# A change to a kernel

A Trainium2 kernel in raw Bass. Each change is traced through the code before it is run; then its result is given, and at the end why.

## The inputs

From the reference program:

~~~python
kernel_name = 'mk_conv_seq_d1_conv_nchw512_r2_243efe'
_drawn_inputs = setup_inputs
def setup_inputs(seed: int=0):
    np.random.seed(seed)
    _w = jnp.asarray
    def _rec_inputs():
        import jax
        import jax.numpy as jnp
        _gk = jax.random.key(seed)
        x = -9.26e-05 + 0.9999 * jax.random.normal(jax.random.fold_in(_gk, 1), (32, 256, 48, 48), jnp.float32)
        return x
    x = _rec_inputs()
    def _L0_conv_setup():
        import jax, jax.numpy as jnp
        import numpy as np
        G = 32
        EPS = 1e-05
        N_ITER = 10
        def isqrt_newton_schulz(A, num_iters):
            B, dim, _ = A.shape
            normA = jnp.linalg.norm(A.reshape(B, -1), axis=1)[:, None, None]
            Y = A / normA
            I = jnp.eye(dim, dtype=A.dtype)[None]
            Z = jnp.broadcast_to(I, A.shape)
            for _ in range(num_iters):
                T = 0.5 * (3.0 * I - Z @ Y)
                Y = Y @ T
                Z = T @ Z
            return Z / jnp.sqrt(normA)
        key = jax.random.key(seed)
        kx, kw, kb = jax.random.split(key, 3)
        x = jax.random.normal(kx, (32, 256, 48, 48), dtype=jnp.float32)
        weight1 = jnp.eye(G, dtype=jnp.float32)[None] + 0.01 * jax.random.normal(kw, (1, G, G), dtype=jnp.float32)
        bias1 = 0.01 * jax.random.normal(kb, (1, G, 1), dtype=jnp.float32)
        return {'x': x, 'weight1': weight1, 'bias1': bias1}
    _L0_conv_all = _L0_conv_setup()
    _L0_conv_in = {k: v for k, v in _L0_conv_all.items() if k in ('weight1', 'bias1')}
    del _L0_conv_all
    return {'x': x, 'L0_conv_weight1': _L0_conv_in['weight1'], 'L0_conv_bias1': _L0_conv_in['bias1']}
def setup_inputs(seed=0):
    import zlib
    import numpy as np
    out = dict(_drawn_inputs(seed))
    spreads = {}
    factors = {'L0_conv_bias1': 5.583}
    for name, (base, spread) in spreads.items():
        noise = np.random.default_rng([zlib.crc32(name.encode()), seed]).standard_normal(out[name].shape)
        drawn = base * np.exp(spread * noise) if base else spread * noise
        out[name] = jnp.asarray(drawn.astype(out[name].dtype))
    for name, factor in factors.items():
        out[name] = (out[name] * factor).astype(out[name].dtype)
    return out
~~~

## The kernel

This version passes the check below. Lines that stand in the diff are not repeated here, as marked.

~~~python
from contextlib import ExitStack
import concourse.bass as bass
from concourse import mybir
FP32 = mybir.dt.float32
FP32R = mybir.dt.float32r
ALU = mybir.AluOpType
ACT = mybir.ActivationFunctionType
AX = mybir.AxisListType
IMAGES, CHANNELS, PIXELS = 32, 256, 48 * 48
G = 32
P = 128
BLOCKS = P // G
HALVES = CHANNELS // P
# ... lines 14 to 36 stand in the diff
    x_v = x.rearrange("n (h p) a b -> n p h (a b)", h=HALVES)
    out_v = out.rearrange("n (h p) a b -> n p h (a b)", h=HALVES)
    ctx = ExitStack()
    with ctx:
        def sb(name, shape, dt=FP32):
            return ctx.enter_context(nc.sbuf_tensor(name, shape, dt))
        def pb(name, shape):
            return ctx.enter_context(nc.psum_tensor(name, shape, FP32))
        def sem(name):
            return ctx.enter_context(nc.semaphore(name))
        xs = [sb(f"image{i}", [P, HALVES, PIXELS]) for i in range(SLOTS)]
        xt = [sb(f"transposed{i}", [P, PIECE]) for i in range(PIECES)]
        parts = [sb(f"parts{i}", [P, 2, PIECE], FP32R) for i in range(IMAGE_PIECES)]
        junk = sb("junk", [P, SHIFT_PIXELS], mybir.dt.bfloat16)
        eye = sb("eye", [P, P])
        eye_col = sb("eye_col", [P, G])
# ... lines 53 to 81 stand in the diff
        y_ps = pb("y_ps", [P, 2, 2 * BANK])
        chain_ps = pb("chain_ps", [P, BANK])
        shift_ps = pb("shift_ps", [P, BANK])
        consts_in = sem("consts_in")
        loaded = [sem(f"loaded{i}") for i in range(SLOTS)]
        stored = [[sem(f"stored{i}_{h}") for h in range(HALVES)] for i in range(SLOTS)]
        eye_ready = sem("eye_ready")
        setup_pool = sem("setup_pool")
        setup_dve = sem("setup_dve")
        consts_ready = sem("consts_ready")
        summed = sem("summed")
        shift_ready = sem("shift_ready")
        shift_copied = sem("shift_copied")
        centred = sem("centred")
        transposed = sem("transposed")
        high_ready = sem("high_ready")
        low_dve = sem("low_dve")
        low_pool = sem("low_pool")
        cov_done = sem("cov_done")
        cov_read = sem("cov_read")
        stats_ready = sem("stats_ready")
        chain_pe = sem("chain_pe")
        chain_dve = sem("chain_dve")
        chain_act = sem("chain_act")
# ... lines 106 to 127 stand in the diff
                sp.dma_start(w_nat[G * b:G * (b + 1), :], weight[0]).then_inc(consts_in, 16)
                sp.dma_start(b_col[G * b:G * (b + 1), :], bias[0]).then_inc(consts_in, 16)
# ... lines 130 to 136 stand in the diff
                        sp.dma_start(xs[n][:, h, :], x_v[bass.ds(SLOTS * r + SLOTS + n, 1), :, h, :].rearrange("o p s -> p (o s)")).then_inc(loaded[n], 16)
        @block.gpsimd
        def _(pool):
            nc.gpsimd.memset(eye[:], 0.0).then_inc(setup_pool, 1)
            pool.wait_ge(setup_pool, 1)
            nc.gpsimd.affine_select(out=eye[:], in_=eye[:], compare_op=ALU.not_equal, fill=1.0, base=0,
                                    pattern=[[-1, P]], channel_multiplier=1).then_inc(eye_ready, 1)
            def low_parts(n):
                for c in range(IMAGE_PIECES):
                    if c % PIECES < POOL_PIECES:
                        pool.wait_ge(high_ready, IMAGE_PIECES * n + c + 1)
                        nc.gpsimd.tensor_tensor(parts[c][:, 1, :], xt[c % PIECES][:], parts[c][:, 0, :].bitcast(FP32),
                                                ALU.subtract).then_inc(low_pool, 1)
            with pool.Fori(0, IMAGES) as n:
# ... lines 151 to 208 stand in the diff
                    act.wait_ge(stored[n][h], 16 * (IMAGES // SLOTS))
        @block.vector
        def _(dve):
            done = [0]
            def then(ins):
                done[0] += 1
# ... lines 215 to 234 stand in the diff
                     + [low_pool] * POOL_PIECES + [low_dve] * (PIECES - POOL_PIECES))
# ... lines 236 to 274 stand in the diff
                    def link(ins):
                        at[0] += 1
# ... lines 277 to 283 stand in the diff
                                                            op0=ALU.mult, op1=ALU.subtract))
                        link(nc.vector.scalar_tensor_tensor(out=cov[:], in0=neg_cov[:], scalar=-1.0, in1=eps_eye[:],
                                                            op0=ALU.mult, op1=ALU.add))
# ... lines 287 to 293 stand in the diff
                                                            op0=ALU.mult, op1=ALU.add))
# ... lines 295 to 360 stand in the diff
                        nc.tensor.matmul(sums, crossed, mean_col[:], start=False, stop=True)
                        nc.tensor.matmul(chain_ps[rows, C_COV + G:C_COV + G + HALVES], mean_col[:], rests, start=True, stop=True)
                        for h in range(HALVES):
                            ins = nc.tensor.matmul(chain_ps[rows, C_OUTER:C_OUTER + G],
                                                   rests[:, h:h + 1].to_broadcast([P, G]), mean_col[:],
                                                   start=h == 0, stop=h == HALVES - 1)
# ... lines 367 to 442 stand in the diff
    import concourse.bacc as bacc
    from concourse.bass_utils import run_bass_kernel_spmd
    nc = bacc.Bacc("TRN2", target_bir_lowering=False, num_devices=1)
    arrays = {"x": np.ascontiguousarray(x), "weight1": np.ascontiguousarray(L0_conv_weight1),
              "bias1": np.ascontiguousarray(L0_conv_bias1)}
    ins = [nc.dram_tensor(name, a.shape, mybir.dt.from_np(a.dtype), kind="ExternalInput").ap()
           for name, a in arrays.items()]
    out = nc.dram_tensor("y", arrays["x"].shape, FP32, kind="ExternalOutput").ap()
    whiten(nc, *ins, out)
    return run_bass_kernel_spmd(nc, [arrays], core_ids=[0]).results[0]["y"]
~~~

## The check

Each version is built for the chip and then run in the instruction-level simulator with its race detector on. The run must end, and the outputs must be finite and agree with the reference within bounds. A version can fail by a data race, a semaphore race, a deadlock, NaN or inf, wrong values, a read of memory that it has not written, or a refusal by the build. The simulator fills memory that was never written with NaN and refuses most reads of bytes that still belong to an earlier tile.

## Change 1, to the kernel above

~~~diff
--- before.py
+++ after.py
@@ -14,23 +14,25 @@
 SAMPLES = CHANNELS // G * PIXELS
 EPS = 1e-5
 NEWTON = 10
-BATCH = BLOCKS
-BATCHES = IMAGES // BATCH
-SLOTS = 2 * BATCH
+PAIR = 2
+PAIRS = IMAGES // PAIR
+SLOTS = 8
+PERIOD = SLOTS // PAIR
+Q = PAIR * G
 SHIFT_PIXELS = PIXELS // 2
 PIECES = 3
 PIECE = PIXELS // PIECES
 IMAGE_PIECES = HALVES * PIECES
 PIECE_BLOCKS = PIECE // P
 POOL_PIECES = 2
-SHIFT_AT = 3 * PIECE_BLOCKS
+SHIFT_AT = 2
 BANK = 512
 GATHER, NORM, FIRST_NEWTON = 0, 1, 2
 FOLD, SPREAD, OFFSET = FIRST_NEWTON + 2 * NEWTON, FIRST_NEWTON + 2 * NEWTON + 1, FIRST_NEWTON + 2 * NEWTON + 2
 PE_STEPS = OFFSET + 1
 DVE_OPS = [5, 8] + [1, 1] * NEWTON + [5, 2, 1]
 DVE_TOTAL = sum(DVE_OPS)
-C_COV, C_OUTER, C_NORM, C_PRODUCT, C_NEXT, C_SPREAD, C_OFFSET = 0, G + HALVES, 2 * G + HALVES, 0, 2 * P, 0, 2 * P
+C_COV, C_OUTER, C_NORM, C_PRODUCT, C_NEXT, C_SPREAD, C_OFFSET = 0, G + HALVES, 2 * G + HALVES, 0, 2 * Q, 0, 2 * Q
 def dve_after(step):
     return sum(DVE_OPS[:step + 1])
 def whiten(nc, x, weight, bias, out):
@@ -53,29 +55,30 @@
         mean_col = sb("mean_col", [P, G])
         shift_mat = sb("shift_mat", [P, P])
         blocks = sb("blocks", [P, BLOCKS, G])
-        pick = sb("pick", [P, BATCH, BLOCKS, G])
-        eps_eye = sb("eps_eye", [P, G])
-        eye15 = sb("eye15", [P, 2, P])
+        pick = sb("pick", [Q, PAIR, BLOCKS, G])
+        eps_eye = sb("eps_eye", [Q, G])
+        eye15 = sb("eye15", [Q, 2, Q])
         w_nat = sb("w_nat", [P, G])
         w_t = sb("w_t", [P, G])
         b_col = sb("b_col", [P, 1])
         shift_sum = sb("shift_sum", [P, 2])
         shift = sb("shift", [P, 2])
         masked = sb("masked", [P, 2, BLOCKS, G])
-        stats = sb("stats", [P, 2, BATCH, 2 * G + HALVES])
-        gathered = sb("gathered", [P, C_NORM])
-        d_col = sb("d_col", [P, 1])
-        neg_cov = sb("neg_cov", [P, G])
-        cov = sb("cov", [P, G])
-        cov_sq = sb("cov_sq", [P, G])
-        col = sb("col", [P, 12])
-        y_start = sb("y_start", [P, 1, G])
-        yz = sb("yz", [P, 2, P])
-        tu = sb("tu", [P, 2, P])
-        folded = sb("folded", [P, G + 1])
-        apply_w = sb("apply_w", [P, BATCH, BLOCKS, G])
-        d_rep = sb("d_rep", [P, BATCH])
-        y_bias = sb("y_bias", [P, BATCH])
+        stats = sb("stats", [P, 2, PAIR, 2 * G + HALVES])
+        gathered = sb("gathered", [Q, C_NORM])
+        d_col = sb("d_col", [Q, 1])
+        neg_cov = sb("neg_cov", [Q, G])
+        cov = sb("cov", [Q, G])
+        cov_sq = sb("cov_sq", [Q, G])
+        col_all = sb("col", [P, 11])
+        yz_all = sb("yz", [P, 2, Q])
+        tu_all = sb("tu", [P, 2, Q])
+        col, yz, tu = col_all[0:Q, :], yz_all[0:Q], tu_all[0:Q]
+        y_start = sb("y_start", [Q, 1, G])
+        folded = sb("folded", [Q, G + 1])
+        apply_w = sb("apply_w", [P, 2, PAIR, BLOCKS, G])
+        d_rep = sb("d_rep", [P, PAIR])
+        y_bias = sb("y_bias", [P, 2, PAIR])
         credits = sb("credits", [P, 16])
         ROW, N2, ROOT, RECIP, TWICE, HALF_RN, RN, ROOT2, RECIP2, TWICE2, RSQ = (col[:, i:i + 1] for i in range(11))
         cov_ps = pb("cov_ps", [P, 2, BANK])
@@ -106,22 +109,28 @@
         y_done = sem("y_done")
         y_read = sem("y_read")
         block = ctx.enter_context(nc.Block())
-        def phases(eng, phase):
-            phase(0, None, 0, 0, None)
-            with eng.Fori(0, BATCHES // 2 - 1) as r:
-                phase(2 * r + 1, 2 * r, 1, r, r)
-                phase(2 * r + 2, 2 * r + 1, 0, r + 1, r)
-            last = BATCHES // 2 - 1
-            phase(BATCHES - 1, BATCHES - 2, 1, last, last)
-            phase(None, BATCHES - 1, 0, None, last)
+        def exists(r, c):
+            return not isinstance(r, int) or 0 <= c < PAIRS
+        def image(r, c, i):
+            return PAIR * PERIOD * r + PAIR * c + i
+        def slot_of(c, i):
+            return PAIR * (c % PERIOD) + i
+        def later(c, i, d):
+            return c + (i + d) // PAIR, (i + d) % PAIR
         def wait_low(eng, half, o, ahead):
             if o < POOL_PIECES:
                 eng.wait_ge(low_pool, POOL_PIECES * (half + ahead) + o + 1)
             else:
                 eng.wait_ge(low_dve, (PIECES - POOL_PIECES) * (half + ahead) + o - POOL_PIECES + 1)
-        def later(k, i, d):
-            k, i = k + (i + d) // BATCH, (i + d) % BATCH
-            return (k, i) if not isinstance(k, int) or k < BATCHES else None
+        def phases(eng, phase):
+            steady = (PAIRS - 4) // PERIOD
+            for c in range(2):
+                phase(0, c)
+            with eng.Fori(0, steady) as r:
+                for c in range(2, 2 + PERIOD):
+                    phase(r, c)
+            for c in range(2 + PERIOD * steady, PAIRS + 2):
+                phase(0, c)
         @block.sync
         def _(sp):
             for b in range(BLOCKS):
@@ -130,7 +139,7 @@
             for n in range(SLOTS):
                 for h in range(HALVES):
                     sp.dma_start(xs[n][:, h, :], x_v[n, :, h, :]).then_inc(loaded[n], 16)
-            with sp.Fori(0, BATCHES // 2 - 1) as r:
+            with sp.Fori(0, IMAGES // SLOTS - 1) as r:
                 for n in range(SLOTS):
                     for h in range(HALVES):
                         sp.wait_ge(stored[n][h], 16 * r + 16)
@@ -151,58 +160,59 @@
                 low_parts(n)
         @block.scalar
         def _(act):
-            def centre(k, use, parity, i):
-                n = BATCH * k + i
-                slot = xs[BATCH * parity + i]
-                act.wait_ge(loaded[BATCH * parity + i], 32 * use + 32)
-                nc.scalar.activation(junk[:], slot[:, 0, 0:SHIFT_PIXELS], ACT.Identity,
-                                     accum_out=shift_sum[:, i % 2:i % 2 + 1]).then_inc(summed, 1)
-                act.wait_ge(shift_ready, n + 1)
-                nc.scalar.copy(shift[:, i % 2:i % 2 + 1], shift_ps[:, 0:1]).then_inc(shift_copied, 1)
-                act.wait_ge(shift_copied, n + 1 + 1)
+            def sum_shift(r, c, i):
+                n = image(r, c, i)
+                act.wait_ge(loaded[slot_of(c, i)], 32 * (r + c // PERIOD) + 32)
+                nc.scalar.activation(junk[:], xs[slot_of(c, i)][:, 0, 0:SHIFT_PIXELS], ACT.Identity,
+                                     accum_out=shift_sum[:, i:i + 1]).then_inc(summed, 1)
+            def centre(r, c, i, h):
+                n = image(r, c, i)
+                if h == 0:
+                    act.wait_ge(shift_ready, n + 1)
+                    nc.scalar.copy(shift[:, i:i + 1], shift_ps[:, 0:1]).then_inc(shift_copied, 1)
+                    act.wait_ge(shift_copied, n + 1 + 1)
+                slot = xs[slot_of(c, i)]
+                nc.scalar.activation(slot[:, h, :], slot[:, h, :], ACT.Identity, bias=shift[:, i:i + 1],
+                                     accum_out=stats[:, c % 2, i, 2 * G + h:2 * G + h + 1]).then_inc(centred, 1)
+            def output(r, c, i, q):
+                m = IMAGE_PIECES * image(r, c, i) + q
+                h, o = q // PIECES, q % PIECES * PIECE
+                if i == 0 and q == 0:
+                    act.wait_ge(chain_dve, DVE_TOTAL * (PERIOD * r + c) + DVE_TOTAL)
+                act.wait_ge(y_done, m + 1)
+                slot = xs[slot_of(c, i)]
+                nc.scalar.activation(slot[:, h, o:o + PIECE], y_ps[:, q % 2, 0:PIECE], ACT.Identity,
+                                     bias=y_bias[:, c % 2, i:i + 1]).then_inc(y_read, 1)
+                if q % PIECES == PIECES - 1:
+                    act.wait_ge(y_read, m + 1 + 2)
+                    n = image(r, c, i)
+                    dst = out_v[n, :, h, :] if isinstance(n, int) else out_v[bass.ds(n, 1), :, h, :].rearrange("o p s -> p (o s)")
+                    act.dma_start(dst, slot[:, h, :]).then_inc(stored[slot_of(c, i)][h], 16)
+            def roots(r, c):
+                s = PERIOD * r + c
+                act.wait_ge(chain_dve, DVE_TOTAL * s + dve_after(GATHER) + 1)
+                nc.scalar.activation(ROOT, N2, ACT.Sqrt).then_inc(chain_act, 1)
+                act.wait_ge(chain_dve, DVE_TOTAL * s + dve_after(GATHER) + 5)
+                nc.scalar.activation(ROOT2, RN, ACT.Sqrt).then_inc(chain_act, 1)
+            def phase(r, c):
+                for i in range(PAIR):
+                    ahead = later(c, i, 2)
+                    for q in range(IMAGE_PIECES):
+                        if exists(r, c - 2):
+                            output(r, c - 2, i, q)
+                        if q == 0 and i == 0 and exists(r, c - 1):
+                            roots(r, c - 1)
+                        if exists(r, ahead[0]):
+                            if q == 0:
+                                sum_shift(r, *ahead)
+                            elif q == SHIFT_AT:
+                                centre(r, *ahead, 0)
+                            elif q == SHIFT_AT + 2:
+                                centre(r, *ahead, 1)
+            for i in range(PAIR):
+                sum_shift(0, 0, i)
                 for h in range(HALVES):
-                    ins = nc.scalar.activation(slot[:, h, :], slot[:, h, :], ACT.Identity,
-                                               bias=shift[:, i % 2:i % 2 + 1],
-                                               accum_out=stats[:, parity, i, 2 * G + h:2 * G + h + 1])
-                    ins.then_inc(centred, 1)
-            def output(s, parity, i):
-                n = BATCH * s + i
-                slot = xs[BATCH * parity + i]
-                for c in range(IMAGE_PIECES):
-                    h, o = c // PIECES, c % PIECES * PIECE
-                    if i == 0 and c == 0:
-                        act.wait_ge(chain_dve, DVE_TOTAL * s + DVE_TOTAL)
-                    act.wait_ge(y_done, IMAGE_PIECES * n + c + 1)
-                    nc.scalar.activation(slot[:, h, o:o + PIECE], y_ps[:, c % 2, 0:PIECE], ACT.Identity,
-                                         bias=y_bias[:, i:i + 1]).then_inc(y_read, 1)
-                    if c % PIECES == PIECES - 1:
-                        act.wait_ge(y_read, IMAGE_PIECES * n + c + 1 + 2)
-                        act.dma_start(out_at(n, h), slot[:, h, :]).then_inc(stored[BATCH * parity + i][h], 16)
-            def out_at(n, h):
-                if isinstance(n, int):
-                    return out_v[n, :, h, :]
-                return out_v[bass.ds(n, 1), :, h, :].rearrange("o p s -> p (o s)")
-            def phase(k, s, parity, k_use, s_use):
-                if s is not None:
-                    act.wait_ge(chain_dve, DVE_TOTAL * s + dve_after(GATHER) + 1)
-                    nc.scalar.activation(ROOT, N2, ACT.Sqrt).then_inc(chain_act, 1)
-                    act.wait_ge(chain_dve, DVE_TOTAL * s + dve_after(GATHER) + 5)
-                    nc.scalar.activation(ROOT2, RN, ACT.Sqrt).then_inc(chain_act, 1)
-                for i in range(BATCH):
-                    if i >= 2 and s is not None:
-                        output(s, 1 - parity, i - 2)
-                        if i == 3:
-                            output(s, 1 - parity, 2)
-                    following = None if k is None else later(k, i, 2)
-                    if following:
-                        if i < BATCH - 2:
-                            centre(k, k_use, parity, i + 2)
-                        else:
-                            centre(k + 1, k_use + parity, 1 - parity, i + 2 - BATCH)
-                if s is not None:
-                    output(s, 1 - parity, 3)
-            centre(0, 0, 0, 0)
-            centre(0, 0, 0, 1)
+                    centre(0, 0, i, h)
             phases(act, phase)
             for n in range(SLOTS):
                 for h in range(HALVES):
@@ -215,20 +225,21 @@
                 ins.then_inc(setup_dve, 1)
                 dve.wait_ge(setup_dve, done[0])
             dve.wait_ge(eye_ready, 1)
-            then(nc.vector.memset(blocks[:], 0.0))
+            for padded in (col_all, yz_all, tu_all, blocks):
+                then(nc.vector.memset(padded[:], 0.0))
             for b in range(BLOCKS):
                 rows = slice(G * b, G * (b + 1))
                 then(nc.vector.memset(blocks[rows, b, :], 1.0))
                 then(nc.vector.tensor_copy(eye_col[rows, :], eye[rows, rows]))
             then(nc.vector.tensor_scalar(mean_col[:], eye_col[:], 1.0 / SAMPLES, None, ALU.mult))
-            then(nc.vector.tensor_scalar(eps_eye[:], eye_col[:], EPS, None, ALU.mult))
+            then(nc.vector.tensor_scalar(eps_eye[:], eye_col[0:Q, :], EPS, None, ALU.mult))
             for b in range(BLOCKS):
                 then(nc.vector.tensor_scalar(shift_mat[:, G * b:G * (b + 1)], eye_col[:],
                                              -1.0 / (BLOCKS * SHIFT_PIXELS), None, ALU.mult))
-                for i in range(BATCH):
-                    then(nc.vector.tensor_copy(pick[:, i, b, :], eye[:, G * i:G * (i + 1)]))
+                for i in range(PAIR):
+                    then(nc.vector.tensor_copy(pick[:, i, b, :], eye[0:Q, G * i:G * (i + 1)]))
             for m in range(2):
-                then(nc.vector.tensor_scalar(eye15[:, m, :], eye[:], 1.5, None, ALU.mult))
+                then(nc.vector.tensor_scalar(eye15[:, m, :], eye[0:Q, 0:Q], 1.5, None, ALU.mult))
             dve.wait_ge(consts_in, 16 * 2 * BLOCKS)
             then(nc.vector.transpose(w_t[:], w_nat[:]))
             ahead = ([shift_copied, stats_ready] + [cov_read, y_read] * 2 + [cov_done] * IMAGE_PIECES
@@ -236,39 +247,39 @@
             for i, free in enumerate(ahead):
                 nc.vector.memset(credits[:, i:i + 1], 0.0).then_inc(free, 1)
             nc.vector.memset(credits[:, len(ahead):len(ahead) + 1], 0.0).then_inc(consts_ready, 1)
-            def transpose(k, parity, i, c):
-                m = IMAGE_PIECES * (BATCH * k + i) + c
-                h, o = c // PIECES, c % PIECES
-                half = HALVES * (BATCH * k + i) + h
+            def transpose(r, c, i, q):
+                h, o = q // PIECES, q % PIECES
+                half = HALVES * image(r, c, i) + h
                 if o == 0:
                     dve.wait_ge(centred, half + 1)
                 wait_low(dve, half, o, 0)
-                nc.vector.transpose(xt[o][:], xs[BATCH * parity + i][:, h, PIECE * o:PIECE * (o + 1)]).then_inc(transposed, 1)
-            def split(k, i, c):
-                m = IMAGE_PIECES * (BATCH * k + i) + c
-                o = c % PIECES
+                nc.vector.transpose(xt[o][:], xs[slot_of(c, i)][:, h, PIECE * o:PIECE * (o + 1)]).then_inc(transposed, 1)
+            def split(r, c, i, q):
+                m = IMAGE_PIECES * image(r, c, i) + q
+                o = q % PIECES
                 dve.wait_ge(transposed, m + 1)
                 dve.wait_ge(cov_done, m + 1)
-                nc.vector.tensor_copy(parts[c][:, 0, :], xt[o][:]).then_inc(high_ready, 1)
+                nc.vector.tensor_copy(parts[q][:, 0, :], xt[o][:]).then_inc(high_ready, 1)
                 if o >= POOL_PIECES:
                     dve.wait_ge(high_ready, m + 1)
-                    nc.vector.tensor_tensor(parts[c][:, 1, :], xt[o][:], parts[c][:, 0, :].bitcast(FP32),
+                    nc.vector.tensor_tensor(parts[q][:, 1, :], xt[o][:], parts[q][:, 0, :].bitcast(FP32),
                                             ALU.subtract).then_inc(low_dve, 1)
-            def covariance_out(k, parity, i):
-                n = BATCH * k + i
+            def covariance_out(r, c, i):
+                n = image(r, c, i)
                 dve.wait_ge(cov_done, IMAGE_PIECES * (n + 1) + IMAGE_PIECES)
                 dve.wait_ge(stats_ready, n + 1)
-                nc.vector.tensor_tensor(masked[:], cov_ps[:, i % 2, 0:2 * P].rearrange("p (m b g) -> p m b g", m=2, b=BLOCKS),
+                nc.vector.tensor_tensor(masked[:], cov_ps[:, i, 0:2 * P].rearrange("p (m b g) -> p m b g", m=2, b=BLOCKS),
                                         blocks[:].unsqueeze(1).to_broadcast([P, 2, BLOCKS, G]), ALU.mult).then_inc(cov_read, 1)
                 dve.wait_ge(cov_read, n + 1 + 2)
-                nc.vector.tensor_reduce(stats[:, parity, i, 0:2 * G].rearrange("p (m g) -> p m g", m=2),
+                nc.vector.tensor_reduce(stats[:, c % 2, i, 0:2 * G].rearrange("p (m g) -> p m g", m=2),
                                         masked[:].rearrange("p m b g -> p m g b"),
                                         AX.X, ALU.add).then_inc(stats_ready, 1)
-            def diagonal(dst, src, n):
+            def diagonal(dst, src, n, rows, count):
                 return nc.vector.tensor_tensor(
-                    dst, src.unsqueeze(2).to_broadcast([P, n, BLOCKS, G]),
-                    blocks[:].unsqueeze(1).to_broadcast([P, n, BLOCKS, G]), ALU.mult)
-            def chain(s, first, last):
+                    dst, src.unsqueeze(2).to_broadcast([rows, n, count, G]),
+                    blocks[0:rows, 0:count, :].unsqueeze(1).to_broadcast([rows, n, count, G]), ALU.mult)
+            def chain(r, c, first, last):
+                s = PERIOD * r + c
                 for t in range(first, last):
                     at = [dve_after(t - 1) if t else 0]
                     dve.wait_ge(chain_pe, PE_STEPS * s + t + 1)
@@ -277,7 +288,7 @@
                         ins.then_inc(chain_dve, 1)
                         dve.wait_ge(chain_dve, DVE_TOTAL * s + at[0])
                     if t == GATHER:
-                        link(nc.vector.tensor_copy(gathered[:], chain_ps[:, 0:C_NORM]))
+                        link(nc.vector.tensor_copy(gathered[:], chain_ps[0:Q, 0:C_NORM]))
                         link(nc.vector.tensor_tensor(d_col[:], gathered[:, G:G + 1], gathered[:, G + 1:G + 2], ALU.add))
                         link(nc.vector.scalar_tensor_tensor(out=neg_cov[:], in0=gathered[:, C_OUTER:C_OUTER + G],
                                                             scalar=d_col[:, 0:1], in1=gathered[:, 0:G],
@@ -287,7 +298,7 @@
                         link(nc.vector.scalar_tensor_tensor(out=cov_sq[:], in0=cov[:], scalar=1.0, in1=cov[:],
                                                             op0=ALU.mult, op1=ALU.mult, accum_out=ROW))
                     elif t == NORM:
-                        link(nc.vector.tensor_copy(N2, chain_ps[:, C_NORM:C_NORM + 1]))
+                        link(nc.vector.tensor_copy(N2, chain_ps[0:Q, C_NORM:C_NORM + 1]))
                         dve.wait_ge(chain_act, 2 * s + 1)
                         link(nc.vector.reciprocal(RECIP, ROOT))
                         link(nc.vector.scalar_tensor_tensor(out=TWICE, in0=N2, scalar=RECIP, in1=ROOT,
@@ -295,66 +306,70 @@
                         link(nc.vector.reciprocal(HALF_RN, TWICE))
                         link(nc.vector.tensor_scalar(RN, HALF_RN, 2.0, None, ALU.mult))
                         link(nc.vector.tensor_scalar(y_start[:, 0, :], cov[:], RN, None, ALU.mult))
-                        link(diagonal(yz[:, 0:1, :].rearrange("p m (b g) -> p m b g", b=BLOCKS), y_start[:], 1))
-                        link(nc.vector.tensor_copy(yz[:, 1, :], eye[:]))
+                        link(diagonal(yz[:, 0:1, :].rearrange("p m (b g) -> p m b g", b=PAIR), y_start[:], 1, Q, PAIR))
+                        link(nc.vector.tensor_copy(yz[:, 1, :], eye[0:Q, 0:Q]))
                     elif t < FOLD and (t - FIRST_NEWTON) % 2 == 0:
                         link(nc.vector.scalar_tensor_tensor(
-                            out=tu[:], in0=chain_ps[:, C_PRODUCT:C_PRODUCT + 2 * P].rearrange("p (m g) -> p m g", m=2),
+                            out=tu, in0=chain_ps[0:Q, C_PRODUCT:C_PRODUCT + 2 * Q].rearrange("p (m g) -> p m g", m=2),
                             scalar=-0.5, in1=eye15[:], op0=ALU.mult, op1=ALU.add))
                     elif t < FOLD:
-                        link(nc.vector.tensor_copy(yz[:], chain_ps[:, C_NEXT:C_NEXT + 2 * P].rearrange("p (m g) -> p m g", m=2)))
+                        link(nc.vector.tensor_copy(yz, chain_ps[0:Q, C_NEXT:C_NEXT + 2 * Q].rearrange("p (m g) -> p m g", m=2)))
                     elif t == FOLD:
                         dve.wait_ge(chain_act, 2 * s + 2)
                         link(nc.vector.reciprocal(RECIP2, ROOT2))
                         link(nc.vector.scalar_tensor_tensor(out=TWICE2, in0=RN, scalar=RECIP2, in1=ROOT2,
                                                             op0=ALU.mult, op1=ALU.add))
                         link(nc.vector.tensor_scalar(RSQ, TWICE2, 0.5, None, ALU.mult))
-                        link(nc.vector.tensor_scalar(folded[:, 0:G], chain_ps[:, C_PRODUCT:C_PRODUCT + G], RSQ, None, ALU.mult))
+                        link(nc.vector.tensor_scalar(folded[:, 0:G], chain_ps[0:Q, C_PRODUCT:C_PRODUCT + G], RSQ, None, ALU.mult))
                         link(nc.vector.tensor_copy(folded[:, G:G + 1], d_col[:]))
                     elif t == SPREAD:
-                        dve.wait_ge(y_read, BATCH * IMAGE_PIECES * s + 2)
-                        new = chain_ps[:, C_SPREAD:C_SPREAD + BATCH * (G + 1)].rearrange("p (i g) -> p i g", i=BATCH)
-                        link(diagonal(apply_w[:], new[:, :, 0:G], BATCH))
+                        if exists(r, c - 2):
+                            dve.wait_ge(y_read, IMAGE_PIECES * image(r, c - 1, 0) + 2)
+                        new = chain_ps[:, C_SPREAD:C_SPREAD + PAIR * (G + 1)].rearrange("p (i g) -> p i g", i=PAIR)
+                        link(diagonal(apply_w[:, c % 2], new[:, :, 0:G], PAIR, P, BLOCKS))
                         link(nc.vector.tensor_copy(d_rep[:].unsqueeze(2), new[:, :, G:G + 1]))
                     else:
-                        link(nc.vector.tensor_scalar(y_bias[:], chain_ps[:, C_OFFSET:C_OFFSET + BATCH], -1.0,
+                        link(nc.vector.tensor_scalar(y_bias[:, c % 2, :], chain_ps[:, C_OFFSET:C_OFFSET + PAIR], -1.0,
                                                      b_col[:, 0:1], ALU.mult, ALU.add))
-            def phase(k, s, parity, k_use, s_use):
-                for i in range(BATCH):
-                    chained = i < 2 and s is not None
-                    following = None if k is None else later(k, i, 1)
-                    for c in range(IMAGE_PIECES):
-                        step = 2 * (IMAGE_PIECES * i + c)
+            def phase(r, c):
+                for i in range(PAIR):
+                    following = later(c, i, 1)
+                    chained, splits = exists(r, c - 1), exists(r, following[0])
+                    for q in range(IMAGE_PIECES):
+                        step = 2 * (IMAGE_PIECES * i + q)
                         if chained:
-                            chain(s, step, step + 1)
-                        if following:
-                            transpose(following[0], parity if i < BATCH - 1 else 1 - parity, following[1], c)
+                            chain(r, c - 1, step, step + 1)
+                        if splits:
+                            transpose(r, *following, q)
                         if chained:
-                            chain(s, step + 1, step + 2)
-                        if following:
-                            split(following[0], following[1], c)
-                    if k is not None:
-                        covariance_out(k, parity, i)
-                    if i == 1 and s is not None:
-                        chain(s, 4 * IMAGE_PIECES, PE_STEPS)
-            for c in range(IMAGE_PIECES):
-                transpose(0, 0, 0, c)
-                split(0, 0, c)
+                            chain(r, c - 1, step + 1, step + 2)
+                        if splits:
+                            split(r, *following, q)
+                    if exists(r, c):
+                        covariance_out(r, c, i)
+                if chained:
+                    chain(r, c - 1, 2 * PAIR * IMAGE_PIECES, PE_STEPS)
+            for q in range(IMAGE_PIECES):
+                transpose(0, 0, 0, q)
+                split(0, 0, 0, q)
             phases(dve, phase)
         @block.tensor
         def _(pe):
-            def shift_of(k, i):
-                n = BATCH * k + i
+            def shift_of(r, c, i):
+                n = image(r, c, i)
                 pe.wait_ge(summed, n + 1)
                 pe.wait_ge(shift_copied, n + 1)
-                nc.tensor.matmul(shift_ps[:, 0:1], shift_mat[:], shift_sum[:, i % 2:i % 2 + 1],
+                nc.tensor.matmul(shift_ps[:, 0:1], shift_mat[:], shift_sum[:, i:i + 1],
                                  start=True, stop=True).then_inc(shift_ready, 1)
-            def chain(s, parity, t):
+            def chain(r, c, t):
+                s = PERIOD * r + c
                 if t == GATHER:
-                    pe.wait_ge(stats_ready, BATCH * s + BATCH + 1)
-                    for i in range(BATCH):
+                    pe.wait_ge(stats_ready, PAIR * s + PAIR + 1)
+                    if exists(r, c - 1):
+                        pe.wait_ge(chain_dve, DVE_TOTAL * s)
+                    for i in range(PAIR):
                         rows = slice(G * i, G * (i + 1))
-                        squares, crossed, rests = (stats[:, parity, i, G * m:min(G * (m + 1), 2 * G + HALVES)] for m in range(3))
+                        squares, crossed, rests = (stats[:, c % 2, i, G * m:min(G * (m + 1), 2 * G + HALVES)] for m in range(3))
                         sums = chain_ps[rows, C_COV:C_COV + G]
                         nc.tensor.matmul(sums, mean_col[:], squares, start=True, stop=False)
                         nc.tensor.matmul(sums, mean_col[:], crossed, start=False, stop=False)
@@ -367,76 +382,70 @@
                     ins.then_inc(chain_pe, 1)
                     return
                 pe.wait_ge(chain_dve, DVE_TOTAL * s + dve_after(t - 1))
-                y_d, z_d = yz[:, 0, :], yz[:, 1, :]
+                y_d, z_d = yz_all[:, 0, :], yz_all[:, 1, :]
                 if t == NORM:
-                    ins = nc.tensor.matmul(chain_ps[:, C_NORM:C_NORM + 1], blocks[:].rearrange("p b g -> p (b g)"),
-                                           ROW, start=True, stop=True)
+                    ins = nc.tensor.matmul(chain_ps[0:Q, C_NORM:C_NORM + 1], blocks[:, 0:PAIR, :].rearrange("p b g -> p (b g)"),
+                                           col_all[:, 0:1], start=True, stop=True)
                 elif t < FOLD and (t - FIRST_NEWTON) % 2 == 0:
-                    nc.tensor.matmul(chain_ps[:, C_PRODUCT:C_PRODUCT + P], z_d, y_d, start=True, stop=True)
-                    ins = nc.tensor.matmul(chain_ps[:, C_PRODUCT + P:C_PRODUCT + 2 * P], y_d, z_d, start=True, stop=True)
+                    nc.tensor.matmul(chain_ps[0:Q, C_PRODUCT:C_PRODUCT + Q], z_d, y_d, start=True, stop=True)
+                    ins = nc.tensor.matmul(chain_ps[0:Q, C_PRODUCT + Q:C_PRODUCT + 2 * Q], y_d, z_d, start=True, stop=True)
                 elif t < FOLD:
-                    nc.tensor.matmul(chain_ps[:, C_NEXT:C_NEXT + P], y_d, tu[:, 0, :], start=True, stop=True)
-                    ins = nc.tensor.matmul(chain_ps[:, C_NEXT + P:C_NEXT + 2 * P], z_d, tu[:, 1, :], start=True, stop=True)
+                    nc.tensor.matmul(chain_ps[0:Q, C_NEXT:C_NEXT + Q], y_d, tu_all[:, 0, :], start=True, stop=True)
+                    ins = nc.tensor.matmul(chain_ps[0:Q, C_NEXT + Q:C_NEXT + 2 * Q], z_d, tu_all[:, 1, :], start=True, stop=True)
                 elif t == FOLD:
-                    ins = nc.tensor.matmul(chain_ps[:, C_PRODUCT:C_PRODUCT + G], z_d, w_t[:], start=True, stop=True)
+                    ins = nc.tensor.matmul(chain_ps[0:Q, C_PRODUCT:C_PRODUCT + G], z_d, w_t[:], start=True, stop=True)
                 elif t == SPREAD:
-                    for i in range(BATCH):
+                    for i in range(PAIR):
                         at = C_SPREAD + (G + 1) * i
                         ins = nc.tensor.matmul(chain_ps[:, at:at + G + 1], pick[:, i, :, :].rearrange("p b g -> p (b g)"),
                                                folded[:], start=True, stop=True)
                 else:
-                    for i in range(BATCH):
+                    for i in range(PAIR):
                         ins = nc.tensor.matmul(chain_ps[:, C_OFFSET + i:C_OFFSET + i + 1],
-                                               apply_w[:, i, :, :].rearrange("p b g -> p (b g)"), d_rep[:, i:i + 1],
+                                               apply_w[:, c % 2, i, :, :].rearrange("p b g -> p (b g)"), d_rep[:, i:i + 1],
                                                start=True, stop=True)
                 ins.then_inc(chain_pe, 1)
-            def covariance(k, i, s, parity, shift_image):
-                if k is not None:
-                    n = BATCH * k + i
+            def covariance(r, c, i, q):
+                n = image(r, c, i)
+                if q == 0:
                     pe.wait_ge(cov_read, n + 1)
-                for b in range(IMAGE_PIECES * PIECE_BLOCKS):
-                    c, o = b // PIECE_BLOCKS, b % PIECE_BLOCKS * P
-                    if k is not None:
-                        if b % PIECE_BLOCKS == 0:
-                            wait_low(pe, HALVES * n + c // PIECES, c % PIECES, 1)
-                        high, low = (parts[c][:, m, o:o + P] for m in range(2))
-                        first, last = b == 0, b == IMAGE_PIECES * PIECE_BLOCKS - 1
-                        nc.tensor.matmul(cov_ps[:, i % 2, 0:2 * P], high, parts[c][:, :, o:o + P], start=first, stop=False)
-                        ins = nc.tensor.matmul(cov_ps[:, i % 2, 0:P], low, low, start=False, stop=last)
-                        if b % PIECE_BLOCKS == PIECE_BLOCKS - 1:
-                            ins.then_inc(cov_done, 1)
-                    if s is not None and i < 2 and b % 3 == 2:
-                        chain(s, 1 - parity, 12 * i + b // 3)
-                    if b == SHIFT_AT and shift_image is not None:
-                        shift_of(*shift_image)
-            def output(s, parity, i):
-                n = BATCH * s + i
-                if i == 0:
-                    pe.wait_ge(chain_dve, DVE_TOTAL * s + DVE_TOTAL)
-                w = apply_w[:, i, :, :].rearrange("p b g -> p (b g)")
-                for c in range(IMAGE_PIECES):
-                    pe.wait_ge(y_read, IMAGE_PIECES * n + c + 1)
-                    h, o = c // PIECES, c % PIECES * PIECE
-                    for a in range(0, PIECE, BANK):
-                        z = min(BANK, PIECE - a)
-                        ins = nc.tensor.matmul(y_ps[:, c % 2, a:a + z], w, xs[BATCH * parity + i][:, h, o + a:o + a + z],
-                                               start=True, stop=True)
-                    ins.then_inc(y_done, 1)
-            def phase(k, s, parity, k_use, s_use):
-                for i in range(BATCH):
-                    if i >= 2 and s is not None:
-                        output(s, 1 - parity, i - 2)
-                        if i == 3:
-                            output(s, 1 - parity, 2)
-                    covariance(k, i, s, parity, None if k is None else later(k, i, 2))
-                    if i == 1 and s is not None:
-                        for t in range(24, PE_STEPS):
-                            chain(s, 1 - parity, t)
-                if s is not None:
-                    output(s, 1 - parity, 3)
+                wait_low(pe, HALVES * n + q // PIECES, q % PIECES, 1)
+                for b in range(PIECE_BLOCKS):
+                    high, low = (parts[q][:, m, P * b:P * (b + 1)] for m in range(2))
+                    first, last = q == 0 and b == 0, q == IMAGE_PIECES - 1 and b == PIECE_BLOCKS - 1
+                    nc.tensor.matmul(cov_ps[:, i, 0:2 * P], high, parts[q][:, :, P * b:P * (b + 1)], start=first, stop=False)
+                    ins = nc.tensor.matmul(cov_ps[:, i, 0:P], low, low, start=False, stop=last)
+                ins.then_inc(cov_done, 1)
+            def output(r, c, i, q):
+                if i == 0 and q == 0:
+                    pe.wait_ge(chain_dve, DVE_TOTAL * (PERIOD * r + c) + DVE_TOTAL)
+                pe.wait_ge(y_read, IMAGE_PIECES * image(r, c, i) + q + 1)
+                h, o = q // PIECES, q % PIECES * PIECE
+                for a in range(0, PIECE, BANK):
+                    z = min(BANK, PIECE - a)
+                    ins = nc.tensor.matmul(y_ps[:, q % 2, a:a + z], apply_w[:, c % 2, i, :, :].rearrange("p b g -> p (b g)"),
+                                           xs[slot_of(c, i)][:, h, o + a:o + a + z], start=True, stop=True)
+                ins.then_inc(y_done, 1)
+            def phase(r, c):
+                for i in range(PAIR):
+                    ahead = later(c, i, 2)
+                    for q in range(IMAGE_PIECES):
+                        step = 2 * (IMAGE_PIECES * i + q)
+                        if exists(r, c):
+                            covariance(r, c, i, q)
+                        if exists(r, c - 1):
+                            chain(r, c - 1, step)
+                        if q == SHIFT_AT and exists(r, ahead[0]):
+                            shift_of(r, *ahead)
+                        if exists(r, c - 2):
+                            output(r, c - 2, i, q)
+                        if exists(r, c - 1):
+                            chain(r, c - 1, step + 1)
+                if exists(r, c - 1):
+                    chain(r, c - 1, PE_STEPS - 1)
             pe.wait_ge(consts_ready, 1)
-            shift_of(0, 0)
-            shift_of(0, 1)
+            for i in range(PAIR):
+                shift_of(0, 0, i)
             phases(pe, phase)
 def kernel(x, L0_conv_weight1, L0_conv_bias1):
     import numpy as np
~~~

### Trace

1. Hunks in order.
- Constants: PAIR=2, PAIRS=16, SLOTS=8, PERIOD=4, Q=64, SHIFT_AT=2, C_NEXT=C_OFFSET=128.
- Buffers: chain tiles shrink to 64 rows; `col_all`, `yz_all`, `tu_all` keep 128; `apply_w`, `y_bias` gain a parity axis.
- `phases`: c=0,1; loop r=0..2 with c=2..5; tail c=14..17.
- SP loop count `IMAGES // SLOTS - 1`=3.
- ACT: `centre` split into `sum_shift` and `centre(h)`; output per piece; `roots` placed after the first output.
- DVE setup: three more memsets, 64-row constants.
- DVE: new indices, 64-row chain, guarded SPREAD wait, new phase.
- PE: new `chain_dve` wait at GATHER, 64-row outputs, new interleaving.

2. Indices. s=4r+c runs 2..13 in the loop and 14..17 in the tail. Pair 5 (r=0,c=5): images 10,11, slots 2,3, `loaded` wait 32*(0+1)+32=64, second load. Pair 6 (r=1,c=2): image 12, slot 4, wait 64, second load. Pair 15: slot 6, 32*3+32=128, fourth load. c%2 equals s%2. PE_STEPS=25, DVE_TOTAL=41; steps 0..23 run in the piece loops and 24 after.

3. Do reloads arrive? In phase c, ACT stores pair c-2 and sums pair c+1, whose slot was stored in phase c-1 (pair c-3). SP waits on `stored[n][h]` in slot order. The store follows all `y_read` of that half, so it follows PE's reads. No cycle here.

4. Prologue and phase 0. PE issues `shift_of(0,0,0)` then `(0,0,1)`, the second needing `summed` 2 and `shift_copied` 2 (credit plus ACT's first copy). ACT supplies both. In phase 0 PE does covariance q=0..2 of image 0, then `shift_of` image 2; ACT has summed it at q=0. DVE has split image 0 in its prologue. Progress holds.

5. Deadlock in steady state? Phase c, i=0.
- PE order per q: cov, chain 2q, shift, output, chain 2q+1. DVE: chain 2q, transpose, chain 2q+1, split. ACT: output, roots, sum.
- q=0: ACT output needs `y_done`; PE output follows GATHER issue and needs only the earlier chain and `y_read`. Roots need `chain_dve` 6 (N2 copy), which needs PE NORM, issued after the output. DVE then waits `chain_act`, which ACT gives. The second root needs 10, reached inside NORM.
- DVE transposes image (c,1) before NORM, needing `centred` 2n+1. ACT centred it in phase c-1, i=1, q=2, needing only PE's shift at that point.
- At i=1 DVE transposes (c+1,0), centred at i=0, q=2 and 4.
- `split` of image n+1 piece q waits `cov_done` m+1 with 6 credits, meaning cov of image n piece q; PE issues it at the top of the same q.
- PE cov of the next image needs `cov_read` n+1 with 2 credits, i.e. image n-2, and low parts split one i earlier. GATHER needs `stats_ready` 2s+3: credit plus 2s+2 reductions, done in phase c-1.
- DVE step 23 (SPREAD, i=1,q=5) waits `y_read` 6*image(c'-1,0)+2, all outputs of pair c'-2, done one phase earlier.
No cycle is found.

6. `chain_ps` bank. PE step t waits for DVE step t-1 complete; DVE waits `chain_pe`. GATHER waits `DVE_TOTAL * s`, covering OFFSET's read of the earlier pair. For s=0 no earlier reader exists. Columns: product 0..127, next 128..255, spread 0..65, offset 128..129.

7. `apply_w[:, c%2]` and `y_bias[:, c%2]` for pair s overwrite pair s-2's. In the loop c-1 runs 1..4 and `exists` is true, so the wait is issued; at r=0, c'=1 the value is 6*0+2=2, met by credits. In the tail c'=13..15 it is issued. `y_read` implies `y_done`, so PE's and ACT's reads are ordered. `d_rep` reuse is ordered by the chain.

8. `stats[:, c%2, i, 64+h]`: ACT writes pair c+1 in phase c at q≥2; PE's GATHER of pair c-1 reads the same parity at phase c, q=0. Ordered? `centre` h=0 waits `shift_ready`, incremented by a matmul issued after GATHER. The Trainium skill, "TensorE: Matmul & The Clock Gate", states matmuls complete in program order. ACT has also waited in `roots` on `chain_dve` past GATHER. Closed. DVE's reduce into pair c+1 comes in phase c+1, after it waited on that GATHER.

9. `shift_sum[:, i]`: written for image n+2 after PE read image n; ACT waited `shift_ready` n+1 in `centre`. `shift[:, i]`: the copy for n+2 overwrites what `centre(n, h=1)` read on ACT. Between them ACT waits on its own `shift_copied` for image n+1, a later instruction than that read; for the prologue, image 1's h=1 read precedes the copy for image 2 and its wait, before image 3's copy. `junk`: consecutive sums are separated by that same wait. `shift_ps`: PE waits `shift_copied` n+1, the copy of n-1.

10. In-place slot accesses. `centre(h=0)` overwrites what `sum_shift` read: ordered via `summed`, PE, `shift_ready`. `centre(h=1)` touches half 1, under the `loaded` wait for both halves. `output` overwrites a piece after `y_done`; DVE's transposes of that image precede its chain, which ACT waits on at i=0,q=0. `y_ps[:, q%2]` spans two banks per parity; PE waits `y_read` m+1 with 2 credits, so read m-2.

11. `cov_ps[:, i]`: one bank per i, `start` at q=0,b=0 only. Interleaved matmuls go to other tensors' banks (2+4+1+1=8), so accumulation bits stay intact.

12. Padding and values. `col_all`, `yz_all`, `tu_all` rows 64..127 are zeroed before `consts_ready`, and only rows 0..63 are rewritten. NORM: lhsT `blocks[:, 0:2, :]` is [128,64], zero below row 64, output 64 rows. Newton: [128,64] operands, zero rows add nothing. FOLD: `z_d` with `w_t` [128,32], lower rows finite. SPREAD: `pick` [64,128], `folded` [64,33], both at partition 0, output 128 rows; `pick[p,i,b,g]`=1 at p=32i+g. `gathered` reads rows 0..63, columns 0..65, written by GATHER for i=0,1. The memset of `col_all` precedes ACT's ROOT write through the chain. DVE inputs all start at partition 0. The shift sample is unchanged.

13. Semaphore races. `loaded[n]`: both DMAs are awaited together; the next load of each half cannot issue until that half is stored. `stored` has one DMA in flight each; the final wait is 64, four stores. In the first loop trip, `image(r, c-1, 0)` with c-1=0 gives 8r, non-negative. Expressions such as `r + c // PERIOD` are of the same register kind as before. Compute semaphores each have one incrementing engine, apart from credits that DVE gives in setup. SBUF does not grow materially.

14. Weighing. No certain fault, cycle or unwritten read was found. The riskiest new access is ACT's accumulator write into `stats` against GATHER of the same parity, closed by `act.wait_ge(shift_ready, n + 1)` and the `chain_dve` waits in `roots`; next is the same-engine reuse of `shift`. The version is forecast to pass.

Verdict before the run: it passes the check (chance of passing: 77 in 100).

### Result

The version passed the check.

## Why change 1 passed

A near version failed with a data race:

~~~text
PsumBankConflict: PSUM bank conflict (core 0): PE WRITE(chain_ps) and the earlier DVE READ(chain_ps) both use PSUM bank 6, partitions 0-31, and nothing orders them: the earlier instruction is DVE instruction #161 and engine PE is only synchronized with DVE instructions through #160.
[cut]
~~~

From that version to this one (the hunks that bear on the fault; 4 others are left out):

~~~diff
--- before.py
+++ after.py
@@ -364,4 +366,6 @@
                 if t == GATHER:
                     pe.wait_ge(stats_ready, PAIR * s + PAIR + 1)
+                    if exists(r, c - 1):
+                        pe.wait_ge(chain_dve, DVE_TOTAL * s)
                     for i in range(PAIR):
                         rows = slice(G * i, G * (i + 1))
~~~

The weak point is `chain_ps`, one PSUM bank reused by every pair. GATHER of pair s writes columns 0..65. DVE's last chain step of pair s-1 (`y_bias[:, c % 2, :]` from `chain_ps[:, C_OFFSET:C_OFFSET + PAIR]`) reads columns 128..129 on all 128 partitions. The Trainium skill, "PSUM — Partial Sum Buffer", gives the rule: two engines in one bank and quadrant collide even on disjoint columns. The message applies the same rule.

`pe.wait_ge(chain_dve, DVE_TOTAL * s)` closes it, since 41·s counts every DVE link of pair s-1.

The near version had only `pe.wait_ge(stats_ready, PAIR * s + PAIR + 1)` there. That count comes from the reduce in `covariance_out(r, c, i)` at i=1, which DVE issues directly before the OFFSET read. PE synchronized through #160 with the read at #161 fits this, so the pair is likely that read and the first GATHER matmul on partitions 0-31.

The kernel before the change had no such wait at GATHER. There DVE ended the chain at `i == 1`, ahead of the batch's last reduce, and PE's `output` waited on `DVE_TOTAL * s + DVE_TOTAL` a phase earlier. The new order puts that `output` wait after GATHER. A run on the chip: not run.

The trace in hindsight. Step 6 decided it: the GATHER wait on `DVE_TOTAL * s` covers OFFSET's read of the earlier pair. One clause of step 12 is false: not all DVE inputs start at partition 0, since the setup copy `nc.vector.tensor_copy(eye_col[rows, :], eye[rows, rows])` also reads from partitions 32, 64 and 96. It has a single input and is unchanged, so the verdict is not affected. Step 14 ranked the `stats` write as the riskiest access, while the near version's failure lies at the `chain_ps` bank of step 6, which step 14 left unnamed. Step 9 assumed that ACT completes in issue order for `shift` and `junk`, citing no page. Step 13 rested the register expressions on the earlier code. The pass settles both for the build and the simulator only.

To carry over. When a change re-interleaves a PE and DVE chain that reuses one PSUM bank, check that the first matmul of each round waits for the last DVE read of the round before, even on disjoint columns. A wait that used to imply this order may now be met one instruction too early.
